# A change to a kernel

A Trainium2 kernel in raw Bass. Each change is traced through the code before it is run; then its result is given, and at the end why.

## The inputs

From the reference program:

~~~python
kernel_name = 'mk_gnn_preln_d4_gnn_r32_f25be0'
~~~

The reference program's inputs, by name, type and shape:

~~~text
x: float32 [50000, 64]
src: int32 [50000]
dst: int32 [50000]
edge_attr_64: float32 [50000, 64]
L0_gnn_W_self0: float32 [64, 64]
L0_gnn_W_neigh0: float32 [64, 64]
L0_gnn_b0: float32 [64]
L0_gnn_W_self1: float32 [64, 64]
L0_gnn_W_neigh1: float32 [64, 64]
L0_gnn_b1: float32 [64]
L1_gnn_l1_wq: float32 [64, 128]
L1_gnn_l1_bq: float32 [128]
L1_gnn_l1_wk: float32 [64, 128]
L1_gnn_l1_bk: float32 [128]
L1_gnn_l1_wv: float32 [64, 128]
L1_gnn_l1_bv: float32 [128]
L1_gnn_l1_ws: float32 [64, 64]
L1_gnn_l1_bs: float32 [64]
L1_gnn_l2_wq: float32 [64, 128]
L1_gnn_l2_bq: float32 [128]
L1_gnn_l2_wk: float32 [64, 128]
L1_gnn_l2_bk: float32 [128]
L1_gnn_l2_wv: float32 [64, 128]
L1_gnn_l2_bv: float32 [128]
L1_gnn_l2_ws: float32 [64, 64]
L1_gnn_l2_bs: float32 [64]
L2_gnn_W1: float32 [128, 64]
L2_gnn_b1: float32 [128]
L2_gnn_W2: float32 [128, 128]
L2_gnn_b2: float32 [128]
L2_gnn_W3: float32 [64, 128]
L2_gnn_b3: float32 [64]
L3_gnn_W_m1: float32 [192, 64]
L3_gnn_b_m1: float32 [64]
L3_gnn_W_m2: float32 [64, 64]
L3_gnn_b_m2: float32 [64]
L3_gnn_W_u1: float32 [64, 64]
L3_gnn_b_u1: float32 [64]
L3_gnn_W_u2: float32 [64, 64]
L3_gnn_b_u2: float32 [64]
L3_gnn_ln_gamma: float32 [64]
L3_gnn_ln_beta: float32 [64]
~~~

## The kernel

This version passes the check below. Parts that the changes do not touch are left out, as marked.

~~~python
import concourse.bass as bass
from concourse import mybir
from contextlib import ExitStack
N = 50000
E = 50000
D = 64
DH = 128
NT = 100
W = 128
T = N // NT
G = 5
GROUPS = T // G
HI, LO = 20, 25
HB = 8
CH = 125
EPAD = 391 * W + W
PADDST = 1 << 20
BIG = 1.0e30
FLOOR = -1.0e29
F32 = mybir.dt.float32
BF16 = mybir.dt.bfloat16
I32 = mybir.dt.int32
ALU = mybir.AluOpType
ACT = mybir.ActivationFunctionType
AX = mybir.AxisListType.X
LN = "red cen sq var ln rstd nrm "
CONV = ("oh he tr_h ht tr_o oht mm_g gt exp_g prod dot tr_a fwd seg sub exp tr_p wm agg den rec state_in state tr ct mm ")
PASS_STAGES = {
# ... lines 29 to 39 left out
NAMES = sorted({n for v in PASS_STAGES.values() for n in v.split()})
LOADS = {0: "x", 1: "idx hs", 2: "idx hs x", 3: "idx hs flag", 4: "idx hs flag x", 5: "idx hs", 6: "idx hs",
         7: "idx hs x", 8: "idx hs ea hr x"}
STORES = {0: "a", 1: "a", 2: "a b", 3: "a", 4: "a b", 5: "a", 6: "a", 7: "a b c", 8: "b"}
EDGE_PASSES = range(1, 9)
SKEWED = (3, 4, 8)
def rank(table, p, name):
    return sum(name in table[q].split() for q in range(p))
def start(p, name):
    return 2 + (GROUPS + 2 * (name == "oh")) * rank(PASS_STAGES, p, name)
def done(p, name, g, par):
    return g + (start(p, name) + par + 1)
def before(p, name, g, par):
    return g + (start(p, name) + par - 1)
def ended(table, p, name, per):
    return per * (GROUPS // 2) * rank(table, p + 1, name)
def loaded(p, name, g):
    return 8 * g + (8 * GROUPS * rank(LOADS, p, name) + 16)
def gathered_at(p, g):
    return 8 * G * g + (8 * G * GROUPS * (p - 1) + 32 * G)
def gathered_before(p, g):
    return 8 * G * g + (8 * G * GROUPS * (p - 1) + 16 * G)
def stored_before(p, name, g):
    return 8 * g + (8 * GROUPS * rank(STORES, p, name) + 16)
def build(nc, a, out):
    ctx = ExitStack()
    with ctx:
        ctx.enter_context(nc.allow_non_contiguous_dma(reason="short index columns and biases"))
        def sb(name, shape, dt=F32):
            return ctx.enter_context(nc.sbuf_tensor(name, shape, dt))
        def sem(name):
            return ctx.enter_context(nc.semaphore(name))
        def dram(name, shape, dt=F32):
            return nc.dram_tensor(name, shape, dt, kind="Internal").ap()
# ... lines 74 to 84 left out
        def tiles_of(table):
            return table.rearrange("(t p) f -> p t f", p=NT)
# ... lines 87 to 92 left out
        ident = sb("ident", [128, 128])
# ... lines 94 to 130 left out
        m65 = sb("m65", [128, 2, G, 65])
# ... lines 132 to 140 left out
        w0, w1, w2, w3 = (sb(f"w{k}", [NT, 2, G, D]) for k in range(4))
# ... lines 142 to 146 left out
        pr = sb("pr", [128, 2, G, 2, 65])
        al = sb("al", [128, 2, 2 * G])
        rowm = sb("rowm", [2 * G, 2, 4, W])
        flags = sb("flags", [2 * G, 2, 2, W])
# ... lines 151 to 189 left out
        P = ctx.enter_context(nc.psum_tensor("psum_all", [128, 8 * 512], F32))
        def pb(k, cols=512, off=0):
            return P[:, k * 512 + off:k * 512 + off + cols]
        def tiles(x, f):
            return x.rearrange("p (u f) -> p u f", f=f)
        IN_BANKS = ((0, 3), (3, G))
        def of_bank(k, part, rows):
            u0, u1 = IN_BANKS[part]
            return pb(k + part, (u1 - u0) * 130)[0:rows, :].rearrange("p (u h f) -> p u h f", h=2, f=65)
        def of_tile(k, u):
            return pb(k + u // 3, 130, (u % 3) * 130)
        S = {n: sem(f"st_{n}") for n in NAMES}
        L = {n: [sem(f"loaded_{n}{par}") for par in range(2)] for n in ("idx", "hs", "hr", "x", "flag", "ea")}
        ST = {n: [sem(f"stored_{n}{par}") for par in range(2)] for n in "abc"}
        gathered = [sem(f"gathered{par}") for par in range(2)]
# ... lines 205 to 229 left out
        SELF = {1: Ht[0], 2: Ht[1], 3: Ht[2], 4: Ht[3], 5: Ht[4], 6: Ht[5], 7: Ht[6], 8: Ht[7]}
        TABLE = dict(SELF)
        TABLE[8] = Ht[8]
        XIN = {0: a["x"], 2: a["x"], 4: X1, 7: X2, 8: X3}
        OUTA = {p: Ht[p] for p in range(8)}
        OUTB = {2: X1, 4: X2, 7: X3, 8: out}
        OUTC = {7: Ht[8]}
        if NPASS < 9:
            OUTA[NPASS - 1] = out
        def pass_written(eng, p):
            for n in STORES[p].split():
                for par in range(2):
                    eng.wait_ge(ST[n][par], 16 + ended(STORES, p, n, 16))
        def hold(eng):
            eng.sem_inc(held, 1)
        XSTEPS = {1: (1, 11), 2: (0, 8), 3: (7, 39), 4: (7, 39), 5: (0, 8), 6: (0, 8), 7: (0, 8), 8: (0, 18)}
        def further(eng, p, xb, xmaxc, body, prepare=None):
            first, each = XSTEPS[p]
            hold(eng)
            with eng.If(xmaxc > W):
                if prepare is not None:
                    prepare()
                    hold(eng)
                if first:
                    eng.reg_add(xb, xb, first)
                with eng.Fori(W, xmaxc, W) as j:
                    body(j)
                    hold(eng)
                    eng.reg_add(xb, xb, each)
        def skewed(eng, half, tails):
            def job(par, i):
                return par, i, i * 2
            half(job(0, 0), None, None)
            half(job(1, 0), job(0, 0), None)
            with eng.Fori(0, GROUPS // 2 - 1) as i:
                half(job(0, i + 1), job(1, i), job(0, i) if tails else None)
                half(job(1, i + 1), job(0, i + 1), job(1, i) if tails else None)
            last = GROUPS // 2 - 1
            half(None, job(1, last), job(0, last) if tails else None)
            if tails:
                half(None, None, job(1, last))
        def at(eng, xb, k):
            return eng.snap(xb, min_val=1, max_val=1 << 30) + k
# ... lines 273 to 375 left out
                def late(par, g):
                    tile0 = bass.ds(g * G + par * G, G)
                    if "hr" in names:
                        sp.wait_ge(S["pre"], before(p, "pre", g, par))
                        sp.dma_start(tiles(hsb[:, par, 0:G * D], D), tiles_of(SELF[p])[:, tile0, :]).then_inc(L["hr"][par], 16)
                    if "x" in names:
                        reader = "cen" if p == 0 else "xadd"
                        sp.wait_ge(S[reader], before(p, reader, g, par))
                        sp.dma_start(xres[:, par, :, :], tiles_of(XIN[p])[:, tile0, :]).then_inc(L["x"][par], 16)
# ... lines 385 to 440 left out
            def const(ins):
                nonlocal k
                k += 1
                ins.then_inc(pool_c, 1)
                pool.wait_ge(pool_c, k)
# ... lines 446 to 494 left out
                def gather(par, g):
                    pool.wait_ge(L["idx"][par], loaded(p, "idx", g))
                    pool.wait_ge(S[reader], before(p, reader, g, par))
                    hold(pool)
                    for u in range(G):
                        pool.indirect_dma_start(rows[:, par, u, 0:width], None, table,
                                                bass.IndirectOffsetOnAxis(ap=nidx[:, par, u:u + 1], axis=0))\
                            .then_inc(gathered[par], 16)
                def windows(par, i):
                    xmaxc = pool.value_load(maxc[0:1, bass.ds(i, 1)], min_val=0, max_val=E)
                    def body(j):
                        pool.wait_ge(baton[p], at(pool, xb, 1))
                        hold(pool)
                        for u in range(G):
                            pool.indirect_dma_start(xrows[:, u, 0:width], None, table,
                                                    bass.IndirectOffsetOnAxis(ap=xsrc[:, u:u + 1], axis=0))\
                                .then_inc(x_g, 16)
                        pool.reg_add(xg, xg, 16 * G)
                        pool.wait_ge(x_g, pool.snap(xg, min_val=1, max_val=1 << 30))
                        pool.sem_inc(baton[p], 1)
# ... lines 515 to 531 left out
        def _(pe):
# ... lines 533 to 575 left out
            def turn_onehots(q, onehot):
                for u in range(G):
                    ins = turn(pb(q + 2 + u // 4, W, (u % 4) * W)[0:NT, :], onehot[:, u, :], ident[:, :])
                return ins
            def node_to_edge(q, par):
                for u in range(G):
                    ins = mm(of_tile(q + 2, u), ohT[:, par, u * W:(u + 1) * W],
                             gS[:, par, u * 130:(u + 1) * 130], start=True, stop=True)
                return ins
            def weighted_sums(q, par, onehot):
                for u in range(G):
                    ins = mm(of_tile(q + 2, u)[0:NT, :], onehot[:, u, :], pr[:, par, u, :, :].rearrange("p h f -> p (h f)"),
                             start=True, stop=True)
                return ins
            def turn_rows(q, par, flag_rows):
                turn(pb(q, 2 * G), rowm[:, par, 1, :], ident[0:2 * G, 0:2 * G])
                return turn(pb(q, 2 * G, 16), flag_rows, ident[0:2 * G, 0:2 * G])
            def pick(q, onehot):
                for k in range(2):
                    for h in range(2):
                        for u in range(G):
                            c = h * G + u
                            ins = mm(pb(q, 1, 32 + 16 * k + c)[0:NT, :], onehot[:, u, :], xcol[:, 1 - k, c:c + 1],
                                     start=True, stop=True)
                return ins
            def turn_features(q, e):
                for u in range(G):
                    ins = turn(pb(q + 2 + u // 4, W, (u % 4) * W)[0:D, :], e[:, u, :], ident[:, :])
                return ins
            def messages(q, par, rows):
                mm(pb(q + 1, G * D), ident[:, :], rows[:, :, 0:D], start=True, stop=False)
                for u in range(G):
                    o = pb(q + 1, D, u * D)
                    mm(o, ohT[:, par, u * W:(u + 1) * W], ysb[:, par, u * D:(u + 1) * D], start=False, stop=False)
                    ins = mm(o, eT[:, par, u * W:(u + 1) * W], m1w[0:D, 2, :], start=False, stop=u == G - 1)
                return ins
            def message_sums(q, par, onehot):
                for u in range(G):
                    ins = mm(pb(q, 65, u * 65)[0:NT, :], onehot[:, u, :], sg[:, par, u, :], start=True, stop=True)
                return ins
            def conv_half(p, front, back, tail):
                l = p - 3
                end = "out" if p == 3 else "xadd"
                def need(name, job):
                    pe.wait_ge(S[name], done(p, name, job[2], job[0]))
                def freed(name, job):
                    pe.wait_ge(S[name], before(p, name, job[2], job[0]))
                f = 4 * front[0] if front else None
                if front:
                    par = front[0]
                    need("he", front)
                    pe.wait_ge(L["hs"][par], loaded(p, "hs", front[2]))
                    freed("ct", front)
                    freed(end, front)
                    hold(pe)
                    for u in range(G):
                        ins = turn(pb(f, NT, u * NT)[0:66, :], hs66[:, par, u, :], ident[0:NT, 0:NT])
                    ins.then_inc(S["tr_h"], 1)
                if back:
                    par = back[0]
                    need("dot", back)
                    turn(pb(4 * par, W)[0:2 * G, :], al[:, par, :], ident[:, :]).then_inc(S["tr_a"], 1)
                if front:
                    par = front[0]
                    need("oh", front)
                    freed("den", front)
                    freed("state_in", front)
                    turn_onehots(f, oh[:, par, :, :]).then_inc(S["tr_o"], 1)
                    need("ht", front)
                    for u in range(G):
                        ins = mm(of_tile(f, u)[0:NT, :], hT[:, par, u * NT:(u + 1) * NT],
                                 qk[:, l, :, :].rearrange("p h f -> p (h f)"), start=True, stop=True)
                    ins.then_inc(S["mm_g"], 1)
                if back:
                    par = back[0]
                    need("exp", back)
                    hold(pe)
                    turn(pb(4 * par + 1, 2 * G), rowm[:, par, 3, :], ident[0:2 * G, 0:2 * G]).then_inc(S["tr_p"], 1)
                if front:
                    need("gt", front)
                    need("oht", front)
                    node_to_edge(f, front[0]).then_inc(S["exp_g"], 1)
                if back:
                    par, i, g = back
                    q = 4 * par
                    xmaxc = pe.value_load(maxc[0:1, bass.ds(i, 1)], min_val=0, max_val=E)
                    need("wm", back)
                    weighted_sums(q, par, oh[:, par, :, :]).then_inc(S["agg"], 1)
                    if True:
                        def prepare():
                            pe.wait_ge(baton[p], at(pe, xb, 1))
                            hold(pe)
                            turn_rows(q, par, flags[:, par, 1, :]).then_inc(baton[p], 1)
                            pe.wait_ge(baton[p], at(pe, xb, 4))
                            hold(pe)
                            pick(q, oh[:, par, :, :]).then_inc(baton[p], 1)
                        def body(j):
# ... lines 673 to 676 left out
                            hold(pe)
                            node_to_edge(q, par).then_inc(baton[p], 1)
                            pe.wait_ge(baton[p], at(pe, xb, 13))
                            hold(pe)
                            turn(pb(q, W)[0:2 * G, :], al[:, par, :], ident[:, :]).then_inc(baton[p], 1)
                            pe.wait_ge(baton[p], at(pe, xb, 18))
                            hold(pe)
                            turn(pb(q + 1, 2 * G), rowm[:, par, 3, :], ident[0:2 * G, 0:2 * G])\
                                .then_inc(baton[p], 1)
                            pe.wait_ge(baton[p], at(pe, xb, 20))
                            hold(pe)
                            weighted_sums(q, par, xoh).then_inc(baton[p], 1)
                            hold(pe)
                            turn_rows(q, par, xflag[:, 1, :]).then_inc(baton[p], 1)
                            pe.wait_ge(baton[p], at(pe, xb, 24))
                            hold(pe)
                            pick(q, xoh).then_inc(baton[p], 1)
                        further(pe, p, xb, xmaxc, body, prepare)
                    need("state", back)
                    for u in range(G):
                        ins = turn(pb(q, NT, u * NT), c128[:, par, u, :], ident[0:NT, 0:NT])
                    ins.then_inc(S["tr"], 1)
                    need("ct", back)
                    for u in range(G):
                        cols = slice(u * NT, (u + 1) * NT)
                        o = pb(q + 1, D, u * D)[0:NT, :]
                        mm(o, ctb[:, par, cols], vw[:, l, :], start=True, stop=False)
                        ins = mm(o, hT[:, par, cols], sw[:, l, :], start=False, stop=True)
                    ins.then_inc(S["mm"], 1)
            def message_half(p, front, back, tail):
                def need(name, job):
                    pe.wait_ge(S[name], done(p, name, job[2], job[0]))
                def freed(name, job):
                    pe.wait_ge(S[name], before(p, name, job[2], job[0]))
                if front:
                    par = front[0]
                    f = 4 * par
                    pe.wait_ge(L["hs"][par], loaded(p, "hs", front[2]))
                    freed("pre", front)
                    for u in range(G):
# ... lines 717 to 755 left out
                if front:
                    par = front[0]
                    pe.wait_ge(L["ea"][par], 5 * loaded(p, "ea", front[2]))
                    need("oht", front)
                    hold(pe)
# ... lines 761 to 766 left out
                if front:
                    par = front[0]
                    pe.wait_ge(gathered[par], gathered_at(p, front[2]))
                    need("yt", front)
                    need("et", front)
                    messages(f, par, m65[:, par, :, :]).then_inc(S["mm_z"], 1)
                if back:
                    par = back[0]
# ... lines 775 to 779 left out
            for p in range(1, NPASS):
# ... lines 781 to 786 left out
                with pe.Fori(0, GROUPS // 2) as i:
                    g = i * 2
                    xmaxc = pe.value_load(maxc[0:1, bass.ds(i, 1)], min_val=0, max_val=E)
                    def need(name, par):
                        pe.wait_ge(S[name], done(p, name, g, par))
                    def freed(name, par):
                        pe.wait_ge(S[name], before(p, name, g, par))
# ... lines 794 to 796 left out
                        def sums_of(par, onehot, m, add):
                            q = 4 * par
                            for u in range(G):
                                c = u * width
                                ins = mm(pb(q + c // 512, width, c % 512)[0:NT, :], onehot[:, u, :], m[:, u, 0:width],
                                         start=not add, stop=not add or u == G - 1 or (c + width) % 512 == 0)
                            return ins
# ... lines 804 to 815 left out
                            def body(j):
                                pe.wait_ge(baton[p], at(pe, xb, 5))
                                hold(pe)
                                sums_of(par, xoh, xrows, False).then_inc(baton[p], 1)
# ... lines 820 to 857 left out
                    elif p == 6:
# ... lines 859 to 864 left out
                        for par in range(2):
                            need("ct", par)
                            freed("relu", par)
                            mm(pb(4 * par + 3, G * NT), g2t[:, :], ctb[:, par, :], start=True, stop=True).then_inc(S["mm"], 1)
                        for par in range(2):
                            need("relu", par)
# ... lines 871 to 891 left out
        def _(act):
# ... lines 893 to 895 left out
            for n in "abc":
                for par in range(2):
                    act.dma_start(prime_d[:, :], ident[0:16, 0:16]).then_inc(ST[n][par], 16)
                    act.wait_ge(ST[n][par], 16)
            for n in ACT_STAGES.split():
# ... lines 901 to 904 left out
            def conv_half(p, front, back, tail):
                def need(name, job):
                    act.wait_ge(S[name], done(p, name, job[2], job[0]))
                def store(name, job, buf, producer, table):
                    need(producer, job)
                    act.dma_start(tiles_of(table)[:, bass.ds(job[2] * G + job[0] * G, G), :], buf).then_inc(ST[name][job[0]], 16)
                if front:
                    par = front[0]
                    need("tr_h", front)
                    fn(hT[:, par, :], pb(4 * par, G * NT)[0:66, :], ACT.Copy).then_inc(S["ht"], 1)
                if tail:
                    par = tail[0]
                    need("cen", tail)
                    fn(w1[:, par, :, :], w0[:, par, :, :], ACT.Square).then_inc(S["sq"], 1)
                if front:
                    par = front[0]
                    need("tr_o", front)
                    fn(ohT[:, par, :], P[0:NT, (4 * par + 2) * 512:(4 * par + 2) * 512 + G * W], ACT.Copy).then_inc(S["oht"], 1)
                if back:
                    par = back[0]
                    need("sub", back)
                    fn(rowm[:, par, 3, :], rowm[:, par, 2, :], ACT.Exp).then_inc(S["exp"], 1)
                if front:
                    par = front[0]
                    need("mm_g", front)
                    fn(gS[:, par, 0:390], pb(4 * par, 390)[0:NT, :], ACT.Copy)
                    fn(gS[:, par, 390:650], pb(4 * par + 1, 260)[0:NT, :], ACT.Copy).then_inc(S["gt"], 1)
                if tail:
                    par = tail[0]
                    need("var", tail)
                    fn(small[:, par, 2, 0:G], small[:, par, 1, 0:G], ACT.Ln, bias=epsc[0:NT, 0:1], scale=1.0 / D)\
                        .then_inc(S["ln"], 1)
                    need("ln", tail)
                    fn(small[:, par, 3, 0:G], small[:, par, 2, 0:G], ACT.Exp, scale=-0.5).then_inc(S["rstd"], 1)
                if back:
                    par, i, g = back
                    xmaxc = act.value_load(maxc[0:1, bass.ds(i, 1)], min_val=0, max_val=E)
                    if True:
                        def body(j):
                            act.wait_ge(baton[p], at(act, xb, 9))
                            fn(ohT[:, par, :], P[0:NT, (4 * par + 2) * 512:(4 * par + 2) * 512 + G * W], ACT.Copy)\
                                .then_inc(baton[p], 1)
                            act.wait_ge(baton[p], at(act, xb, 17))
                            fn(rowm[:, par, 3, :], rowm[:, par, 2, :], ACT.Exp).then_inc(baton[p], 1)
                            act.wait_ge(baton[p], at(act, xb, 31))
                            fn(xs[:, 3:5, :], xs[:, 3:5, :], ACT.Exp).then_inc(baton[p], 1)
                        further(act, p, xb, xmaxc, body)
                    need("tr", back)
                    fn(ctb[:, par, :], pb(4 * par, G * NT), ACT.Copy).then_inc(S["ct"], 1)
                if tail:
                    store("a", tail, w3[:, tail[0], :, :], "nrm", OUTA[p])
                if back and p == 3:
                    need("mm", back)
                    act.wait_ge(ST["a"][par], stored_before(p, "a", g))
                    fn(w3[:, par, :, :], tiles(pb(4 * par + 1, G * D)[0:NT, :], D), ACT.Copy).then_inc(S["out"], 1)
                    store("a", back, w3[:, par, :, :], "out", OUTA[p])
                if back and p == 4:
                    store("b", back, w2[:, par, :, :], "xadd", OUTB[p])
            def message_half(p, front, back, tail):
                def need(name, job):
                    act.wait_ge(S[name], done(p, name, job[2], job[0]))
                if front:
                    par = front[0]
                    need("tr_h", front)
                    fn(hT[0:65, par, :], pb(4 * par, G * NT)[0:65, :], ACT.Copy).then_inc(S["ht"], 1)
                if tail:
                    par = tail[0]
                    need("cen", tail)
                    fn(w1[:, par, :, :], w0[:, par, :, :], ACT.Square).then_inc(S["sq"], 1)
                if back:
                    par, i, g = back
                    xmaxc = act.value_load(maxc[0:1, bass.ds(i, 1)], min_val=0, max_val=E)
                    if True:
                        def body(j):
# ... lines 979 to 986 left out
                            act.wait_ge(baton[p], at(act, xb, 11))
                            fn(z1[:, par, :], z1[:, par, :], ACT.Exp, scale=-1.0).then_inc(baton[p], 1)
                            act.wait_ge(baton[p], at(act, xb, 12))
                            fn(z2[:, par, :], z1[:, par, :], ACT.Ln, bias=epsc[:, 1:2]).then_inc(baton[p], 1)
                            act.wait_ge(baton[p], at(act, xb, 14))
                            fn(z1[:, par, :], z2[:, par, :], ACT.Exp).then_inc(baton[p], 1)
                        further(act, p, xb, xmaxc, body)
                if front:
                    par = front[0]
                    need("tr_o", front)
                    fn(ohT[:, par, :], P[0:NT, (4 * par + 2) * 512:(4 * par + 2) * 512 + G * W], ACT.Copy).then_inc(S["oht"], 1)
                if back:
                    par = back[0]
# ... lines 1000 to 1005 left out
                if tail:
# ... lines 1007 to 1010 left out
                    need("ln", tail)
                    fn(small[:, par, 3, 0:G], small[:, par, 2, 0:G], ACT.Exp, scale=-0.5).then_inc(S["rstd"], 1)
                if front:
                    par = front[0]
                    need("tr_e", front)
                    fn(eT[:, par, :], P[0:D, (4 * par + 2) * 512:(4 * par + 2) * 512 + G * W], ACT.Copy).then_inc(S["et"], 1)
                if back:
# ... lines 1018 to 1020 left out
                    need("uabs", back)
                    fn(ue[:, par, :], ue[:, par, :], ACT.Exp, scale=-1.0).then_inc(S["u1"], 1)
                    need("u1", back)
                    fn(ue[:, par, :], ue[:, par, :], ACT.Ln, bias=epsc[0:D, 1:2]).then_inc(S["u2"], 1)
# ... lines 1025 to 1028 left out
                if back:
                    par = back[0]
                    need("ulsig", back)
                    fn(ue[:, par, :], ue[:, par, :], ACT.Exp).then_inc(S["u3"], 1)
                if front:
                    par = front[0]
                    need("abs", front)
                    fn(z1[:, par, :], z1[:, par, :], ACT.Exp, scale=-1.0).then_inc(S["e1"], 1)
                    need("e1", front)
                    fn(z2[:, par, :], z1[:, par, :], ACT.Ln, bias=epsc[:, 1:2]).then_inc(S["e2"], 1)
# ... lines 1039 to 1061 left out
                    def need(name, par):
                        act.wait_ge(S[name], done(p, name, g, par))
                    def freed(name, par):
                        act.wait_ge(S[name], before(p, name, g, par))
                    def store(name, par, buf, producer, table):
                        need(producer, par)
                        act.dma_start(tiles_of(table)[:, bass.ds(g * G + par * G, G), :], buf).then_inc(ST[name][par], 16)
# ... lines 1069 to 1122 left out
        def _(dve):
            v = nc.vector
            k = 0
            def step(ins):
                nonlocal k
                k += 1
                ins.then_inc(s_dve, 1)
                dve.wait_ge(s_dve, k)
            def split(x, q, r, by):
                step(v.tensor_scalar(q[:, :], x[:, :], 1.0 / by, None, ALU.mult))
                step(v.tensor_copy(dwork[:, :], q[:, :]))
                step(v.tensor_copy(q[:, :], dwork[:, :]))
                step(v.scalar_tensor_tensor(r[:, :], q[:, :], -float(by), x[:, :], ALU.mult, ALU.add))
                step(v.tensor_scalar(c1[:, :], r[:, :], 0.0, None, ALU.is_lt))
                step(v.tensor_tensor(q[:, :], q[:, :], c1[:, :], ALU.subtract))
                step(v.scalar_tensor_tensor(r[:, :], c1[:, :], float(by), r[:, :], ALU.mult, ALU.add))
                step(v.tensor_scalar(c1[:, :], r[:, :], float(by), None, ALU.is_ge))
                step(v.tensor_tensor(q[:, :], q[:, :], c1[:, :], ALU.add))
                step(v.scalar_tensor_tensor(r[:, :], c1[:, :], -float(by), r[:, :], ALU.mult, ALU.add))
# ... lines 1142 to 1162 left out
            dve.wait_ge(s_load, 16 * N_WEIGHT_LOADS)
            v.tensor_tensor(swrow[0:1, :, :], bvrow[0:1, :, 0, :], bvrow[0:1, :, 1, :], ALU.add).then_inc(s_sw, 1)
            dve.wait_ge(s_sw, 1)
            v.tensor_scalar(swrow[0:1, :, :], swrow[0:1, :, :], 0.5, None, ALU.mult).then_inc(w_dve, 1)
# ... lines 1167 to 1204 left out
            def by_node(table, tile0, f):
                return table[:, tile0].unsqueeze(2).broadcast_to([NT, G, f])
            def bias5(n):
                return bias_b[n][:, :].unsqueeze(1).broadcast_to([NT, G, D])
            def small5(par, row, f):
                return small[:, par, row, 0:G].unsqueeze(2).broadcast_to([NT, G, f])
            def heads(x, rows, f):
                return x.rearrange("p (h u) -> p u h", h=2).unsqueeze(3).broadcast_to([rows, G, 2, f])
            def both(x):
                return x.unsqueeze(2).broadcast_to([128, G, 2, 65])
            def onehots(into, rel):
                return v.tensor_tensor(into, iota_f[:, 0:NT].unsqueeze(1).broadcast_to([128, G, NT]),
                                       rel.unsqueeze(2).broadcast_to([128, G, NT]), ALU.is_equal)
            xb = dve.alloc_register("xb_dve")
            def job_helpers(p, job):
                par, i, g = job
                def baton_at(n):
                    dve.wait_ge(baton[p], at(dve, xb, n))
                def xonehots(par, n):
                    v.tensor_copy(xdf[:, :], xdst[:, :]).then_inc(baton[p], 1)
                    baton_at(n + 1)
                    v.tensor_tensor(xdf[:, :], xdf[:, :], base_f[:, bass.ds(g * G + par * G, G)], ALU.subtract)\
                        .then_inc(baton[p], 1)
                    baton_at(n + 2)
                    onehots(xoh[:, :, :], xdf[:, :]).then_inc(baton[p], 1)
                return baton_at, xonehots
            def conv_half(p, front, back, tail):
                def need(name, job):
                    dve.wait_ge(S[name], done(p, name, job[2], job[0]))
                def freed(name, job):
                    dve.wait_ge(S[name], before(p, name, job[2], job[0]))
                if front:
                    par, i, g = front
                    freed("tr_h", front)
                    v.tensor_copy(hs66[:, par, :, D + 1], hasedge[:, bass.ds(g * G + par * G, G)]).then_inc(S["he"], 1)
                if back:
                    par, i, g = back
                    q = 4 * par
                    need("tr_a", back)
                    dve.wait_ge(L["flag"][par], 2 * loaded(p, "flag", g))
                    v.tensor_tensor_scan(rowm[:, par, 0, :], flags[:, par, 0, :], pb(q, W)[0:2 * G, :], -BIG,
                                         ALU.add, ALU.max).then_inc(S["fwd"], 1)
                    need("fwd", back)
                    v.tensor_tensor_scan(rowm[:, par, 1, W - 1::-1], flags[:, par, 1, W - 1::-1],
                                         rowm[:, par, 0, W - 1::-1], -BIG, ALU.add, ALU.max).then_inc(S["seg"], 1)
                    need("seg", back)
                    v.tensor_tensor(rowm[:, par, 2, :], pb(q, W)[0:2 * G, :], rowm[:, par, 1, :],
                                    ALU.subtract).then_inc(S["sub"], 1)
                if tail:
                    par = tail[0]
                    need("xadd", tail)
                    v.reduce_sum(small[:, par, 0, 0:G], w2[:, par, :, :], AX).then_inc(S["red"], 1)
                    need("red", tail)
                    v.scalar_tensor_tensor(w0[:, par, :, :], small5(par, 0, D), -1.0 / D, w2[:, par, :, :],
                                           ALU.mult, ALU.add).then_inc(S["cen"], 1)
                if back:
                    par = back[0]
                    need("tr_p", back)
                    v.tensor_tensor(pr[:, par, :, :, :], both(m65[:, par, :, :]),
                                    heads(pb(q + 1, 2 * G), 128, 65), ALU.mult).then_inc(S["wm"], 1)
                if tail:
                    par = tail[0]
                    need("sq", tail)
                    v.reduce_sum(small[:, par, 1, 0:G], w1[:, par, :, :], AX).then_inc(S["var"], 1)
                if front:
                    par = front[0]
                    need("exp_g", front)
                    dve.wait_ge(gathered[par], gathered_at(p, front[2]))
                    for part, (u0, u1) in enumerate(IN_BANKS):
                        ins = v.tensor_tensor(pr[:, par, u0:u1, :, :], of_bank(4 * par + 2, part, 128),
                                              both(m65[:, par, :, :])[:, u0:u1], ALU.mult)
                    ins.then_inc(S["prod"], 1)
                if back:
                    par, i, g = back
                    xmaxc = dve.value_load(maxc[0:1, bass.ds(i, 1)], min_val=0, max_val=E)
                    sums = [of_bank(q + 2, part, NT) for part in range(2)]
                    den = small[:, par, 5, :]
                    den2 = den.rearrange("p (h u) -> p u h", h=2)
                    cview = c128[:, par, :, :].rearrange("p u (h f) -> p u h f", h=2)
                    baton_at, xonehots = job_helpers(p, back)
                    need("agg", back)
# ... lines 1286 to 1296 left out
                    if True:
# ... lines 1298 to 1300 left out
                        def node_maxima(into, n):
                            v.tensor_scalar(xcol[:, 0, :], pb(q, 2 * G, 16), -1.0, None, ALU.is_lt).then_inc(baton[p], 1)
                            baton_at(n + 1)
                            v.tensor_tensor(xcol[:, 1, :], pb(q, 2 * G), xcol[:, 0, :], ALU.mult).then_inc(baton[p], 1)
                            baton_at(n + 3)
                            v.tensor_scalar(xs[:, 1, :], pb(q, 2 * G, 48)[0:NT, :], -FLOOR, FLOOR, ALU.mult, ALU.add)\
                                .then_inc(baton[p], 1)
                            baton_at(n + 4)
                            v.tensor_tensor(into, xs[:, 1, :], pb(q, 2 * G, 32)[0:NT, :], ALU.add).then_inc(baton[p], 1)
                            baton_at(n + 5)
                        def prepare():
                            for part, (u0, u1) in enumerate(IN_BANKS):
                                ins = v.tensor_copy(state[:, u0:u1], sums[part])
                            ins.then_inc(baton[p], 1)
                            baton_at(2)
                            node_maxima(mx, 2)
                        def body(j):
                            baton_at(2)
                            xonehots(par, 2)
                            baton_at(5)
                            v.tensor_scalar(xrf[:, :], xrow[:, :], -BIG, None, ALU.mult).then_inc(baton[p], 1)
                            baton_at(6)
                            for s in range(2):
                                v.tensor_tensor(xflag[:, s, 1 - s:W - s], xrf[:, 1:W], xrf[:, 0:W - 1],
                                                ALU.subtract).then_inc(baton[p], 1)
                                baton_at(7 + s)
                            baton_at(11)
# ... lines 1328 to 1335 left out
                            v.tensor_tensor_scan(rowm[:, par, 0, :], xflag[:, 0, :], pb(q, W)[0:2 * G, :], -BIG,
                                                 ALU.add, ALU.max).then_inc(baton[p], 1)
                            baton_at(15)
                            v.tensor_tensor_scan(rowm[:, par, 1, W - 1::-1], xflag[:, 1, W - 1::-1],
# ... lines 1340 to 1342 left out
                            v.tensor_tensor(rowm[:, par, 2, :], pb(q, W)[0:2 * G, :], rowm[:, par, 1, :],
                                            ALU.subtract).then_inc(baton[p], 1)
                            baton_at(19)
                            v.tensor_tensor(pr[:, par, :, :, :], both(xm65[:, :, :]), heads(pb(q + 1, 2 * G), 128, 65),
# ... lines 1347 to 1351 left out
                            ins.then_inc(baton[p], 1)
                            v.tensor_tensor(xs[:, 2, :], mx, xs[:, 0, :], ALU.max).then_inc(baton[p], 1)
                            baton_at(29)
                            v.tensor_tensor(xs[:, 3, :], mx, xs[:, 2, :], ALU.subtract).then_inc(baton[p], 1)
                            v.tensor_tensor(xs[:, 4, :], xs[:, 0, :], xs[:, 2, :], ALU.subtract).then_inc(baton[p], 1)
                            baton_at(32)
                            v.tensor_copy(mx, xs[:, 2, :]).then_inc(baton[p], 1)
# ... lines 1359 to 1361 left out
                            baton_at(35)
                            v.tensor_tensor(state, state, xsum, ALU.add).then_inc(baton[p], 1)
                            baton_at(36)
                            v.tensor_scalar(den2, state[:, :, :, D], 1e-16, None, ALU.add).then_inc(baton[p], 1)
                            baton_at(37)
                            v.reciprocal(den, den).then_inc(baton[p], 1)
                            baton_at(38)
                            v.tensor_tensor(cview, state[:, :, :, 0:D], heads(den, NT, D), ALU.mult)\
                                .then_inc(baton[p], 1)
                            baton_at(39)
                        further(dve, p, xb, xmaxc, body, prepare)
                    dve.sem_inc(S["state"], 1)
                if front:
                    par = front[0]
                    need("prod", front)
                    v.reduce_sum(al[:, par, :].rearrange("p (h u) -> p u h", h=2), pr[:, par, :, :, :], AX)\
                        .then_inc(S["dot"], 1)
                if tail:
                    par, i, g = tail
                    need("rstd", tail)
                    v.tensor_tensor(small[:, par, 3, 0:G], small[:, par, 3, 0:G], dinv[:, bass.ds(g * G + par * G, G)],
                                    ALU.mult).then_inc(S["rsc"], 1)
                    need("rsc", tail)
                    dve.wait_ge(ST["a"][par], stored_before(p, "a", g))
                    v.scalar_tensor_tensor(w3[:, par, :, :], w0[:, par, :, :], 0.0, small5(par, 3, D),
                                           ALU.max, ALU.mult).then_inc(S["nrm"], 1)
                if back:
                    par, i, g = back
                    onehots(oh[:, par, :, :], drel[:, bass.ds(g * G + (2 + par) * G, G)]).then_inc(S["oh"], 1)
                    if p == 4:
                        need("mm", back)
                        dve.wait_ge(L["x"][par], loaded(p, "x", g))
                        dve.wait_ge(ST["b"][par], stored_before(p, "b", g))
                        v.tensor_tensor(w2[:, par, :, :], tiles(pb(q + 1, G * D)[0:NT, :], D),
                                        xres[:, par, :, :], ALU.add).then_inc(S["xadd"], 1)
                hold(dve)
            def message_half(p, front, back, tail):
                def need(name, job):
                    dve.wait_ge(S[name], done(p, name, job[2], job[0]))
                def freed(name, job):
                    dve.wait_ge(S[name], before(p, name, job[2], job[0]))
                if tail:
                    par = tail[0]
                    need("pre", tail)
                    v.reduce_sum(small[:, par, 0, 0:G], w2[:, par, :, :], AX).then_inc(S["red"], 1)
                    need("red", tail)
                    v.scalar_tensor_tensor(w0[:, par, :, :], small5(par, 0, D), -1.0 / D, w2[:, par, :, :],
                                           ALU.mult, ALU.add).then_inc(S["cen"], 1)
                if back:
                    par, i, g = back
# ... lines 1412 to 1419 left out
                    if True:
                        def body(j):
# ... lines 1422 to 1424 left out
                            v.scalar_tensor_tensor(z2[:, par, :], pb(q + 1, G * D), 0.0, z2[:, par, :],
                                                   ALU.min, ALU.subtract).then_inc(baton[p], 1)
                            baton_at(15)
                            v.tensor_tensor(sg[:, par, :, 0:D], tiles(pb(q + 1, G * D), D), tiles(z1[:, par, :], D),
# ... lines 1429 to 1440 left out
                if back:
                    par = back[0]
                    need("mm", back)
                    v.tensor_scalar(uz[:, par, :], pb(q + 3, G * NT)[0:D, :], u1b[:, 0:1], None, ALU.add).then_inc(S["ub"], 1)
                if tail:
                    par, i, g = tail
# ... lines 1447 to 1462 left out
                    v.tensor_tensor(w3[:, par, :, :], w0[:, par, :, :], xres[:, par, :, :], ALU.add).then_inc(S["xadd"], 1)
# ... lines 1464 to 1504 left out
                    def need(name, par):
                        dve.wait_ge(S[name], done(p, name, g, par))
                    def freed(name, par):
                        dve.wait_ge(S[name], before(p, name, g, par))
                    def tile0(par):
                        return bass.ds(g * G + par * G, G)
                    def baton_at(n):
                        dve.wait_ge(baton[p], at(dve, xb, n))
                    def xonehots(par, n):
                        v.tensor_copy(xdf[:, :], xdst[:, :]).then_inc(baton[p], 1)
                        baton_at(n + 1)
                        v.tensor_tensor(xdf[:, :], xdf[:, :], base_f[:, tile0(par)], ALU.subtract).then_inc(baton[p], 1)
                        baton_at(n + 2)
                        onehots(xoh[:, :, :], xdf[:, :]).then_inc(baton[p], 1)
                    def next_onehots():
                        for par in range(2):
                            need("agg", par)
                            onehots(oh[:, par, :, :], drel[:, bass.ds(g * G + (2 + par) * G, G)]).then_inc(S["oh"], 1)
# ... lines 1523 to 1526 left out
                            def mean(rows, signal, sem_of):
                                hold(dve)
                                signal(v.tensor_copy(deg[:, tile0(par)], rows[:, :, D]), "deg")
                                signal(v.tensor_scalar(inv, deg[:, tile0(par)], 1.0, None, ALU.max), "max")
                                hold(dve)
                                signal(v.reciprocal(inv, inv), "rec")
                                signal(v.tensor_tensor(c128[:, par, :, 0:D], rows[:, :, 0:D],
                                                       by_node(invdeg, tile0(par), D), ALU.mult), "ev")
                            def main_signal(ins, name):
                                ins.then_inc(S[name], 1)
                                need(name, par)
# ... lines 1538 to 1541 left out
                            def prepare():
                                v.tensor_copy(state, sums).then_inc(baton[p], 1)
                                baton_at(1)
                            def body(j):
                                baton_at(2)
                                xonehots(par, 2)
                                baton_at(6)
                                v.tensor_tensor(state, state, sums, ALU.add).then_inc(baton[p], 1)
                                baton_at(7)
                                steps = [7]
                                def x_signal(ins, name):
                                    steps[0] += 1
                                    ins.then_inc(baton[p], 1)
                                    baton_at(steps[0])
                                mean(state, x_signal, None)
# ... lines 1557 to 1571 left out
                            def body(j):
                                xsum = tiles(xt[:, 0:G * width], width)
                                baton_at(2)
                                xonehots(par, 2)
                                baton_at(6)
                                v.tensor_tensor(xsum, sums, by_node(scale, tile0(par), width), ALU.mult)\
                                    .then_inc(baton[p], 1)
                                baton_at(7)
                                v.tensor_tensor(into, into, xsum, ALU.add).then_inc(baton[p], 1)
                                baton_at(8)
# ... lines 1582 to 1660 left out
NPASS = 9
PE_STAGES = "tr mm mm2 agg tr_h tr_o mm_g exp_g tr_a tr_p mm_y tr_e mm_z"
ACT_STAGES = "ct out relu exp ht oht gt yt et abs uabs e1 e2 e3 u1 u2 u3 sq ln rstd"
DVE_STAGES = ("oh he ev state state_in deg max rec den xadd prod dot fwd seg sub wm pre prob rsc red cen var nrm gam bet "
              "lsig silu ub ulsig usilu")
POOL_CONSTS = 22
CNT_DONE, SCOL_DONE, FLAG_DONE, WSF_DONE = 25, 28, 32, 37
W_DVE = 11
N_WEIGHT_LOADS = 46
def kernel(**inputs):
# ... lines 1671 to 1676 left out
    for name in sorted(inputs):
        x = _np.ascontiguousarray(inputs[name])
        arrays[f"in_{name}_dram"] = x
        args[name] = nc.dram_tensor(f"in_{name}_dram", x.shape, _mybir.dt.from_np(x.dtype), kind="ExternalInput").ap()
    out = nc.dram_tensor("out_0_dram", (N, D), F32, kind="ExternalOutput").ap()
# ... lines 1682 to 1685 left out
~~~

## The check

Each version is built for the chip and then run in the instruction-level simulator with its race detector on. The run must end, and the outputs must be finite and agree with the reference within bounds. A version can fail by a data race, a semaphore race, a deadlock, NaN or inf, wrong values, a read of memory that it has not written, or a refusal by the build. The simulator fills memory that was never written with NaN and refuses most reads of bytes that still belong to an earlier tile. The race detector takes semaphore waits and drains, with what follows from them, as order. Queue order serves between TensorE's matmuls and transposes, except in the row-tile case below; on another engine it does not order a compute instruction's write after an earlier compute instruction's read, whatever the distance. It also counts as data races, when nothing orders them, two engines on one PSUM bank and 32-partition quadrant, reads included; two matmuls from different row tiles of one tiling mode into one bank and quadrant; and two Pool instructions in which different Q7 cores both read or both write the same 16 partitions, the cores being counted from each operand's start partition. A wait on an engine's compute instruction covers its earlier compute instructions. Most reads of SBUF or PSUM bytes last written under another tensor's name are refused, padding included.

## Change 1, to the kernel above

~~~diff
--- before.py
+++ after.py
@@ -631,30 +631,24 @@
                     for u in range(G):
                         ins = turn(pb(f, NT, u * NT)[0:66, :], hs66[:, par, u, :], ident[0:NT, 0:NT])
                     ins.then_inc(S["tr_h"], 1)
-                if back:
-                    par = back[0]
-                    need("dot", back)
-                    turn(pb(4 * par, W)[0:2 * G, :], al[:, par, :], ident[:, :]).then_inc(S["tr_a"], 1)
                 if front:
                     par = front[0]
                     need("oh", front)
                     freed("den", front)
                     freed("state_in", front)
                     turn_onehots(f, oh[:, par, :, :]).then_inc(S["tr_o"], 1)
+                if back:
+                    par = back[0]
+                    need("exp", back)
+                    hold(pe)
+                    turn(pb(4 * par + 1, 2 * G), rowm[:, par, 3, :], ident[0:2 * G, 0:2 * G]).then_inc(S["tr_p"], 1)
+                if front:
+                    par = front[0]
                     need("ht", front)
                     for u in range(G):
                         ins = mm(of_tile(f, u)[0:NT, :], hT[:, par, u * NT:(u + 1) * NT],
                                  qk[:, l, :, :].rearrange("p h f -> p (h f)"), start=True, stop=True)
                     ins.then_inc(S["mm_g"], 1)
-                if back:
-                    par = back[0]
-                    need("exp", back)
-                    hold(pe)
-                    turn(pb(4 * par + 1, 2 * G), rowm[:, par, 3, :], ident[0:2 * G, 0:2 * G]).then_inc(S["tr_p"], 1)
-                if front:
-                    need("gt", front)
-                    need("oht", front)
-                    node_to_edge(f, front[0]).then_inc(S["exp_g"], 1)
                 if back:
                     par, i, g = back
                     q = 4 * par
@@ -692,6 +686,11 @@
                             hold(pe)
                             pick(q, xoh).then_inc(baton[p], 1)
                         further(pe, p, xb, xmaxc, body, prepare)
+                if front:
+                    need("gt", front)
+                    need("oht", front)
+                    node_to_edge(f, front[0]).then_inc(S["exp_g"], 1)
+                if back:
                     need("state", back)
                     for u in range(G):
                         ins = turn(pb(q, NT, u * NT), c128[:, par, u, :], ident[0:NT, 0:NT])
@@ -703,6 +702,9 @@
                         mm(o, ctb[:, par, cols], vw[:, l, :], start=True, stop=False)
                         ins = mm(o, hT[:, par, cols], sw[:, l, :], start=False, stop=True)
                     ins.then_inc(S["mm"], 1)
+                if front:
+                    need("dot", front)
+                    turn(pb(f, W)[0:2 * G, :], al[:, front[0], :], ident[:, :]).then_inc(S["tr_a"], 1)
             def message_half(p, front, back, tail):
                 def need(name, job):
                     pe.wait_ge(S[name], done(p, name, job[2], job[0]))
@@ -920,10 +922,6 @@
                     par = front[0]
                     need("tr_o", front)
                     fn(ohT[:, par, :], P[0:NT, (4 * par + 2) * 512:(4 * par + 2) * 512 + G * W], ACT.Copy).then_inc(S["oht"], 1)
-                if back:
-                    par = back[0]
-                    need("sub", back)
-                    fn(rowm[:, par, 3, :], rowm[:, par, 2, :], ACT.Exp).then_inc(S["exp"], 1)
                 if front:
                     par = front[0]
                     need("mm_g", front)
@@ -951,9 +949,14 @@
                         further(act, p, xb, xmaxc, body)
                     need("tr", back)
                     fn(ctb[:, par, :], pb(4 * par, G * NT), ACT.Copy).then_inc(S["ct"], 1)
+                if front:
+                    par = front[0]
+                    need("sub", front)
+                    fn(rowm[:, par, 3, :], rowm[:, par, 2, :], ACT.Exp).then_inc(S["exp"], 1)
                 if tail:
                     store("a", tail, w3[:, tail[0], :, :], "nrm", OUTA[p])
                 if back and p == 3:
+                    par, i, g = back
                     need("mm", back)
                     act.wait_ge(ST["a"][par], stored_before(p, "a", g))
                     fn(w3[:, par, :, :], tiles(pb(4 * par + 1, G * D)[0:NT, :], D), ACT.Copy).then_inc(S["out"], 1)
@@ -1237,19 +1240,6 @@
                     par, i, g = front
                     freed("tr_h", front)
                     v.tensor_copy(hs66[:, par, :, D + 1], hasedge[:, bass.ds(g * G + par * G, G)]).then_inc(S["he"], 1)
-                if back:
-                    par, i, g = back
-                    q = 4 * par
-                    need("tr_a", back)
-                    dve.wait_ge(L["flag"][par], 2 * loaded(p, "flag", g))
-                    v.tensor_tensor_scan(rowm[:, par, 0, :], flags[:, par, 0, :], pb(q, W)[0:2 * G, :], -BIG,
-                                         ALU.add, ALU.max).then_inc(S["fwd"], 1)
-                    need("fwd", back)
-                    v.tensor_tensor_scan(rowm[:, par, 1, W - 1::-1], flags[:, par, 1, W - 1::-1],
-                                         rowm[:, par, 0, W - 1::-1], -BIG, ALU.add, ALU.max).then_inc(S["seg"], 1)
-                    need("seg", back)
-                    v.tensor_tensor(rowm[:, par, 2, :], pb(q, W)[0:2 * G, :], rowm[:, par, 1, :],
-                                    ALU.subtract).then_inc(S["sub"], 1)
                 if tail:
                     par = tail[0]
                     need("xadd", tail)
@@ -1259,6 +1249,7 @@
                                            ALU.mult, ALU.add).then_inc(S["cen"], 1)
                 if back:
                     par = back[0]
+                    q = 4 * par
                     need("tr_p", back)
                     v.tensor_tensor(pr[:, par, :, :, :], both(m65[:, par, :, :]),
                                     heads(pb(q + 1, 2 * G), 128, 65), ALU.mult).then_inc(S["wm"], 1)
@@ -1266,14 +1257,6 @@
                     par = tail[0]
                     need("sq", tail)
                     v.reduce_sum(small[:, par, 1, 0:G], w1[:, par, :, :], AX).then_inc(S["var"], 1)
-                if front:
-                    par = front[0]
-                    need("exp_g", front)
-                    dve.wait_ge(gathered[par], gathered_at(p, front[2]))
-                    for part, (u0, u1) in enumerate(IN_BANKS):
-                        ins = v.tensor_tensor(pr[:, par, u0:u1, :, :], of_bank(4 * par + 2, part, 128),
-                                              both(m65[:, par, :, :])[:, u0:u1], ALU.mult)
-                    ins.then_inc(S["prod"], 1)
                 if back:
                     par, i, g = back
                     xmaxc = dve.value_load(maxc[0:1, bass.ds(i, 1)], min_val=0, max_val=E)
@@ -1373,9 +1356,30 @@
                     dve.sem_inc(S["state"], 1)
                 if front:
                     par = front[0]
+                    need("exp_g", front)
+                    dve.wait_ge(gathered[par], gathered_at(p, front[2]))
+                    for part, (u0, u1) in enumerate(IN_BANKS):
+                        ins = v.tensor_tensor(pr[:, par, u0:u1, :, :], of_bank(4 * par + 2, part, 128),
+                                              both(m65[:, par, :, :])[:, u0:u1], ALU.mult)
+                    ins.then_inc(S["prod"], 1)
+                if front:
+                    par = front[0]
                     need("prod", front)
                     v.reduce_sum(al[:, par, :].rearrange("p (h u) -> p u h", h=2), pr[:, par, :, :, :], AX)\
                         .then_inc(S["dot"], 1)
+                if front:
+                    par, i, g = front
+                    f = 4 * par
+                    need("tr_a", front)
+                    dve.wait_ge(L["flag"][par], 2 * loaded(p, "flag", g))
+                    v.tensor_tensor_scan(rowm[:, par, 0, :], flags[:, par, 0, :], pb(f, W)[0:2 * G, :], -BIG,
+                                         ALU.add, ALU.max).then_inc(S["fwd"], 1)
+                    need("fwd", front)
+                    v.tensor_tensor_scan(rowm[:, par, 1, W - 1::-1], flags[:, par, 1, W - 1::-1],
+                                         rowm[:, par, 0, W - 1::-1], -BIG, ALU.add, ALU.max).then_inc(S["seg"], 1)
+                    need("seg", front)
+                    v.tensor_tensor(rowm[:, par, 2, :], pb(f, W)[0:2 * G, :], rowm[:, par, 1, :],
+                                    ALU.subtract).then_inc(S["sub"], 1)
                 if tail:
                     par, i, g = tail
                     need("rstd", tail)
~~~

### Trace

1. Hunks in diff order.
   - PE `conv_half`: `tr_a` (bank 4*par, reads `al`) leaves the back block. `tr_p` (bank 4*par+1) moves before `mm_g`. `exp_g` (banks f+2, f+3) moves from before `agg` to after `further`. `tr_a` returns at the end of the half, for `front`.
   - ACT `conv_half`: `exp` leaves the back block and returns after `ct`, for `front`, with `par = front[0]`. The `p == 3` block gains `par, i, g = back`.
   - DVE `conv_half`: `fwd`, `seg`, `sub` (rowm rows 0 to 2, bank 4*par) leave the back block and return after `dot`, for `front`. `q = 4 * par` moves into the `wm` block. `prod` moves after `dve.sem_inc(S["state"], 1)`.

2. Job numbering. `skewed` gives half k the front job k, back job k-1 and tail job k-2, with par = job mod 2. GROUPS = 100, so jobs are 0 to 99. Half 0 has only a front; half 1 has front 0-based job 1 and back job 0; the half after the last front has back 99 and no front. Front and tail share a par, and back has the other.

3. Can the new order deadlock?
   - PE order: `tr_h(k)`, `tr_o(k)`, `tr_p(k-1)`, `mm_g(k)`, `agg(k-1)`, further, `exp_g(k)`, `tr(k-1)`, `mm(k-1)`, `tr_a(k)`.
   - DVE order: `he(k)`, red/cen(k-2), `wm(k-1)`, `var`, aggregate work and `state(k-1)`, `prod(k)`, `dot(k)`, `fwd/seg/sub(k)`, `nrm(k-2)`, `oh`, `xadd(k-1)`.
   - ACT order: `ht`, `sq`, `oht`, `gt`, `ln`/`rstd`, further, `ct(k-1)`, `exp(k)`, stores.
   - `tr_p(k-1)` waits for `exp(k-1)`, which ACT now issues in half k-1. `tr(k-1)` waits for `state`, which no longer stands behind `prod`. `mm` waits for `ct`, and ACT reaches `ct` before `exp(k)`. `tr_a(k)` waits for `dot(k)`, fed by `exp_g(k)`, issued earlier on PE. `exp(k)` waits for `sub(k)`, fed by `tr_a(k)`. No cycle appears among these three.

4. Do the counts still match? Each of `tr_a`, `fwd`, `seg`, `sub`, `exp` is incremented once for each job, in job order. `need(..., front)` for job k asks for start + k + 1, which is the value after its own increment. Half 0 issues job 0 and the last half issues none, 100 in all. That matches.

5. Is the flag load early enough? `dve.wait_ge(L["flag"][par], 2 * loaded(p, "flag", g))` is now met one half sooner. The SP lines that issue it are left out. Any wait there on a front or back stage of job k-2, even on `state`, is met in half k-1, but the lines cannot be checked.

6. PSUM bank f in half k. `mm_g` writes f and f+1 and `gt` reads them; PE waits for `gt` before `exp_g`, so `tr_a` follows that read. `sub(k)` reads bank f; the later PE write there waits for `state(k)`, or in `prepare` for a DVE baton, both later than `sub`. `tr_p(k)` writes f+1 after `exp(k)`. `agg(k)` writes f+2 and f+3, last read by `prod(k)`; PE has waited for `dot(k)`. No bank conflict is found.

7. SBUF for the moved work.
   - `wm(k)` overwrites `pr[:, par]` that `dot(k)` read. DVE waits for `tr_p(k)`, whose chain runs back through `exp`, `sub`, `tr_a` and `dot`. Ordered.
   - `rowm` row 3: `exp(k)` writes after ACT waited for `tr(k-2)`, later on PE than `tr_p(k-2)`. Ordered.
   - `al`: `dot(k)` writes after DVE waited for `tr_a(k-2)`, and after `agg(k-2)`. Any extra window of job k-2 ended in half k-1. Ordered.
   - The further loop of job k-1 touches only the back par of `ohT`, `rowm`, `al` and `pr`, while the front's data sits in the other par.

8. Are Python names still right after the moves?
   - PE: the inserted `exp_g` block uses `front[0]` and does not rebind `par`, so `tr` and `mm` still see the back par. `mm_g` has its own `par = front[0]`.
   - DVE: `q` is set in the `wm` block from `back`. The final back block rebinds `par, i, g = back` before `oh` and `xadd`.
   - ACT: the new block runs `par = front[0]`. `store("a", tail, ...)` uses `tail[0]`. The `p == 3` block rebinds. The next lines do not: `if back and p == 4:` then `store("b", back, w2[:, par, :, :], "xadd", OUTB[p])`. Whenever a front exists, this `par` is the front's. Before the change it was the back's.

9. Follow it in pass 4.
   - Half 1: front job 1, back job 0. The store waits for `xadd(0)`, writes the DRAM tiles of job 0, increments `ST["b"][0]`, but reads `w2[:, 1]`. The result for job 0 is in `w2[:, 0]`. X2 gets old contents.
   - Half 2: front job 2, back job 1. It reads `w2[:, 0]`, which holds job 0's sum, and writes it to job 1's tiles.
   - Middle half 50: back job 49, reads `w2[:, 0]`, holding job 48's sum. The final half has no front, so job 99 is right.

10. Is that read ordered with the next write of the same bytes? In half 2, DVE writes `xadd(1)` into `w2[:, 1]`. Its waits are `mm(1)`, `L["x"][1]` and `ST["b"][1] >= stored_before(4, "b", 0)`. The half 1 DMA reads `w2[:, 1]` but signals `ST["b"][0]`. That semaphore is waited for only by `xadd(2)` in half 3. ACT goes on after issuing the DMA, so waits on later ACT or PE work show only that it was issued, and the Trainium skill's DMA page makes the completion semaphore the only proof that a DMA is done. `L["x"][1]` belongs to a different DMA. So the DMA read of `w2[:, 1]` and the DVE write of it have no order.

11. Could something fail earlier? Pass 3 rebinds `par` and its output store uses the right buffer. A never-written read of `w2[:, 1]` in half 1 is conceivable, but pass 2 also has output "b" and an earlier message pass reduces over `w2[:, par]`, so both pars should hold old data. Wrong X2 values would appear only in the comparison at the end.

12. Weighing. The reordering itself holds in the printed lines. The stale `par` in ACT's pass 4 store is certain on every half with a front and a back. It gives an unordered DMA read against the DVE `xadd` write, which the race detector should report during pass 4, and wrong rows of X2, which would be seen only after the run. The forecast is a data race, with wrong values as the second candidate.

Verdict before the run: it fails with a data race (chance of passing: 3 in 100).

### Result

The version failed with a data race.

~~~text
RaceCondition: Single-core race (core 0)
WRITE(w2) without proper synchronization with prior op READ(w2) that updates stored_b0 to 832, but this WRITE only waited on stored_b0 >= 816. The prior op is SDMA packets on HWDGE queue of Activation (qActDynamicHW) engines 0,1,2,3,4,5,6,7,8,9 (#506 on engine 0).
Prior Instruction I-9858 : ACT DMACopy wait:S[st_xadd]>=103 out=[dt.float32@x2_set:[[64, 100], [6400, 5], [1, 64]]] in=[dt.float32@w2_set+320:[[640, 100], [64, 5], [1, 64]]] queue=qActDynamicHW mode=Copy oob_is_err=True cce_op=AluOpType.bypass single_packet=False ant_dge_precooked=True  update:S[stored_b0]+=16
Current Instruction I-13088 : DVE TensorTensor wait:S[stored_b1]>=R[DVE_tmp_13085] out=[dt.float32@w2_set+320:[[640, 100], [1, 320]]] in=[dt.float32@psum_all_set+2560:[[4096, 100], [1, 320]], dt.float32@xres_set+320:[[640, 100], [1, 320]]] op=AluOpType.add  update:S[st_xadd]++1
~~~

## Trying a fix

Step 10 found it: instruction I-9858, the job 0 store of pass 4 (`st_xadd` at least 103), reads `w2_set+320`, the par 1 half, but signals `stored_b0`, reaching 832. `xadd(1)`, I-13088, waits for `stored_b1`. The slice needs the back job's parity.

~~~diff
--- before.py
+++ after.py
@@ -963,5 +963,5 @@
                     store("a", back, w3[:, par, :, :], "out", OUTA[p])
                 if back and p == 4:
-                    store("b", back, w2[:, par, :, :], "xadd", OUTB[p])
+                    store("b", back, w2[:, back[0], :, :], "xadd", OUTB[p])
             def message_half(p, front, back, tail):
                 def need(name, job):
~~~

Buffer, destination tiles and `ST["b"]` semaphore now all follow the back job, so the existing wait before the next `xadd` into that half covers the DMA read. No count or space changes. Pass 3 completed with the moved stages, and the other printed uses of `par` are rebound correctly. What remains is a hidden fault in the rest of pass 4 or in wrong values seen only at the end. Chance of passing: 90 in 100.

The patched version passed the check.

The run confirms that the patch cures the fault: the check ends without a race and the outputs agree with the reference. The moved stages stay as the change placed them, with no wait added and no overlap given up. No other printed place needs mending, and the forecast's worry about a further hidden fault in pass 4 did not come true. The patched version was not run on a chip.

## Why change 1 failed

The deciding rule, from the message and in agreement with the Trainium skill on DMA: issuing a DMA does not show that it is done; here only its full completion increment does. Before the change `par` was the back job's, so buffer and semaphore matched. A chip would be harmed too (not run): by the code, every `store("b", back, ...)` of pass 4 in a half with a front sends the other parity's buffer to the back job's tiles, whatever the timing.

The trace in hindsight. The forecast before the first run was right; steps 8 and 10 decided it. Step 10 is false in "waited for only by `xadd(2)` in half 3": the `xadd` of each even job of pass 4 waits for `ST["b"][0]`, and `pass_written` waits for it too; the first later wait that covers this store is `xadd(2)`'s. Nothing failed before the reported pair, so the doubts in steps 5 and 11, which rested on left-out lines, did not materialise. Step 11 is also false in "an earlier message pass reduces over `w2[:, par]`": `message_half` waits for the `ea` loads, which `LOADS` lists for pass 8 alone, so that pass comes after pass 4. The second candidate, wrong rows of X2, comes from the same line and is absent from the patched version.

To carry over. When a block that assigns a shared Python name such as `par` is moved within a function, check every later use of that name on each branch: here one sibling branch was rebound and the other was not, so the buffer and its completion semaphore came from different jobs.
